# A change to a kernel

A Trainium2 kernel in Tile. Each change is traced through the code before it is run; then its result is given, and at the end why.

## The inputs

The reference program's inputs, by name, type and shape:

~~~text
x: float32 [4, 1024, 256]
ctx_1024: float32 [4, 77, 256]
L0_xattn_Wq: float32 [256, 1024]
L0_xattn_bq: float32 [1024]
L0_xattn_Wk: float32 [256, 1024]
L0_xattn_bk: float32 [1024]
L0_xattn_Wv: float32 [256, 1024]
L0_xattn_bv: float32 [1024]
L0_xattn_Wo: float32 [1024, 256]
L0_xattn_bo: float32 [256]
L0_xattn_gamma: float32 [256]
L0_xattn_beta: float32 [256]
L0_ffn_Wg: float32 [256, 32]
L0_ffn_W1: float32 [32, 256, 128]
L0_ffn_W2: float32 [32, 128, 256]
L0_ffn_W3: float32 [32, 256, 128]
L0_ffn_Ws1: float32 [256, 256]
L0_ffn_Ws2: float32 [256, 256]
L0_ffn_Ws3: float32 [256, 256]
~~~

## The kernel

This version passes the check below. Parts that the changes do not touch are left out, as marked.

~~~python
from contextlib import ExitStack, contextmanager
import concourse.bass as bass
import concourse.tile as tile
from concourse import mybir
from concourse.bass import ds
from concourse.masks import make_identity, make_upper_triangular
from concourse._compat import with_exitstack
F32 = mybir.dt.float32
I32 = mybir.dt.int32
U32 = mybir.dt.uint32
AF = mybir.ActivationFunctionType
ALU = mybir.AluOpType
AX = mybir.AxisListType
P = 128
NE = 32
NOSYNC = mybir.DependencyInfo(mybir.DependencyClass.NoSync, mybir.DependencyReason.DATA)
SYNC = mybir.DependencyInfo(mybir.DependencyClass.Sync, mybir.DependencyReason.DATA)
TOPK = 4
LINES = 33
PLACES = LINES * P
AUX = 16
@with_exitstack
# ... lines 23 to 45 left out
):
    nc = tc.nc
    T, D = x.shape
    B, SK, _ = cx.shape
    HD = Wq.shape[1]
    NH, DH = 16, 64
    NM = HD // P
    KC = D // P
    TB = 512
    NB = T // TB
    NC = TB // P
    HS = Ws1.shape[1]
    H = W1.shape[2]
    CAP = 4 * T * TOPK // NE
    NJ = T * TOPK // P + NE
    NA, BA = 48, 5
    NM_ = T * TOPK // P
    BE, BM = 3, NB - 2
    NE_ = NA + NE
    assert BE * TB * TOPK // P + NE <= NE_ and BM * TB * TOPK // P + NE <= NM_
    NR = 3
    NV = NR * NE
    RG = 8
    assert BA * TB * TOPK - NE * (P - 1) > (NA - 1) * P
    ROW = D + AUX
    IDX, CODE, WGT, OFF = D, D + TOPK, D + 2 * TOPK, D + 3 * TOPK
    NK = NC * TOPK
    KEYS = NH * SK
    KT = (KEYS + P - 1) // P
    GROUPS = ((0, 6), (6, 11), (11, 16))
    const = ctx.enter_context(tc.tile_pool(name="const", bufs=1))
    dram = ctx.enter_context(tc.tile_pool(name="dram", bufs=1, space=bass.MemoryType.DRAM))
    ps = ctx.enter_context(tc.tile_pool(name="ps", bufs=8, space=bass.MemoryType.PSUM))
    xr = dram.tile([NE * PLACES + P, ROW], F32, tag="xr", name="xr")
    ys = dram.tile([T * TOPK + NJ * P, D], F32, tag="ys", name="ys")
    def bank(name):
        return ps.tile([P, 512], F32, tag="bank", name=name)
    ident = const.tile([P, P], F32, name="ident")
    make_identity(nc, ident)
    tri = const.tile([P, P], F32, name="tri")
    make_upper_triangular(nc, tri, diag=False)
    ones = const.tile([P, P], F32, name="ones")
    nc.gpsimd.memset(ones, 1.0)
    neg_half = const.tile([P, NC], F32, name="neg_half")
    nc.gpsimd.memset(neg_half, -0.5)
    iota_e = const.tile([P, NE], F32, name="iota_e")
    nc.gpsimd.iota(iota_e, [[1, NE]], base=0, channel_multiplier=0, allow_small_or_imprecise_dtypes=True)
    iota_j = const.tile([NV, NJ - NA], F32, name="iota_j")
    nc.gpsimd.iota(iota_j, [[1, NJ - NA]], base=0, channel_multiplier=0, allow_small_or_imprecise_dtypes=True)
    iota_c = const.tile([P, T * TOPK // P], F32, name="iota_c")
# ... lines 96 to 102 left out
    iota_p = const.tile([P, 1], F32, name="iota_p")
    nc.gpsimd.iota(iota_p, [[0, 1]], base=0, channel_multiplier=1, allow_small_or_imprecise_dtypes=True)
    first_e = const.tile([NV, 1], F32, name="first_e")
    number = const.tile([NV, 1], F32, name="number")
# ... lines 107 to 116 left out
    y0 = [const.tile([P, NC, D], F32, name=f"y0_{b}") for b in range(NB)]
# ... lines 118 to 121 left out
    behind = const.tile([P, NJ - NA], F32, name="behind")
# ... lines 123 to 129 left out
    xnd = dram.tile([NB, P, KC, TB], F32, tag="xnd", name="xnd")
    scatters, early, sents = [], [], []
    late_stack, att_stack, bw_stack = ExitStack(), ExitStack(), ExitStack()
    shx = ctx.enter_context(tc.tile_pool(name="shx", bufs=1))
    rt = ctx.enter_context(tc.tile_pool(name="rt", bufs=3, side="right"))
    sm = ctx.enter_context(tc.tile_pool(name="sm", bufs=4, side="right"))
    late = late_stack.enter_context(tc.tile_pool(name="late", bufs=1, side="right"))
    bw = bw_stack.enter_context(tc.tile_pool(name="bw", bufs=1, reuse_waits="tile"))
    gamma_b = late.tile([P, D], F32, name="gamma_b")
    beta_b = late.tile([P, D], F32, name="beta_b")
    wg = late.tile([P, KC, NE], F32, name="wg")
    EW = KC * 2 * H + D
    SEQ = KC * KEYS + KT * D
    we = bw.tile([P, NE * EW], F32, name="we")
# ... lines 144 to 147 left out
    def load_experts(e0, e1, part):
        if part < 4:
            k, i = part // 2, part % 2
            src = (W1, W3)[i][e0:e1, k * P : (k + 1) * P, :].rearrange("e p h -> p e h")
            nc.sync.dma_start(experts[:, e0:e1, (2 * k + i) * H : (2 * k + i + 1) * H], src)
        else:
            nc.sync.dma_start(experts[:, e0:e1, KC * 2 * H :], W2[e0:e1].rearrange("e h d -> h e d"))
    parts, e0 = {}, 0
    for b in range(B):
        e1 = (b + 1) * SEQ // EW if b < B - 1 else -(-B * SEQ // EW)
        for part in range(5):
            parts[(b + 1) * (T // B) // P + 1 + part] = e0, e1, part
# ... lines 160 to 162 left out
    def load(blk):
        nc.sync.dma_start(y0[blk], x[blk * TB : (blk + 1) * TB, :].rearrange("(c p) d -> p c d", p=P))
        return y0[blk]
    def halves(b, k):
        f = KC * HD // 2 // k
        return [y0[b + i].rearrange("p c d -> p (c d)").rearrange("p (k f) -> p k f", f=f) for i in range(2)]
    runs = {}
    @contextmanager
    def as_written():
        block = nc.cur_bb.bb
        if block is not runs.get(None):
            runs.clear()
            runs[None] = block
        n0 = len(block.instructions)
        yield
        assert nc.cur_bb.bb is block
        kinds = {i.name: "row" for i in scatters} | {i.name: "result" for i in sents}
        for i in block.instructions[n0:]:
            kind = kinds.get(i.name)
            before, run, of = runs.get(i.engine, ([], [], None))
            if kind is None or kind != of:
                before, run = run, []
            for name in before:
                tc.add_manual_dep(i, name, NOSYNC, reason="as written")
            runs[i.engine] = before, run + [i.name], kind
    def rstd_of(mv, eps, name):
        ve = sm.tile([P, NC], F32, tag="ve", name=f"ve_{name}")
        nc.gpsimd.tensor_scalar_add(ve, mv[:, :, 1], eps)
        rs = sm.tile([P, NC], F32, tag="rs", name=f"rs_{name}")
        nc.gpsimd.tensor_tensor(rs, ve, neg_half, ALU.pow)
        return rs
    def stats(mv, c, src, name):
        st = sm.tile([P, nc.vector.BN_STATS_DIM], F32, tag="st", name=f"st_{name}")
        nc.vector.bn_stats(st, src)
        nc.vector.bn_aggr(mv[:, c, :], st)
    def shift(mv, rs, name):
        sh = sm.tile([P, NC], F32, tag="sh", name=f"sh_{name}")
        nc.vector.scalar_tensor_tensor(sh, mv[:, :, 0], -1.0, rs, ALU.mult, ALU.mult)
        return sh
    def normal(dst, src, rs, sh, c):
        nc.scalar.activation(dst, src, AF.Identity, bias=sh[:, c : c + 1], scale=rs[:, c : c + 1])
    def means(name):
        return sm.tile([P, NC, 2], F32, tag="mv", name=f"mv_{name}", bufs=6)
    xts, qbs, qTs, mvs, probs, sums, pTs, xns, xnTs, lgs, ohs, tops, rows, hTs, pfs = ({} for _ in range(15))
    cums = {0: late.tile([P, NC, NE], F32, tag="cum", name="cum_0", bufs=2)}
    nc.gpsimd.memset(cums[0][:, 0, :], 0.0)
    NT = NB * NC
    sxs, sgs = {}, {}
    ws13 = shx.tile([P, KC, 2, HS], F32, name="ws13")
    ws2 = shx.tile([P, HS // P, D], F32, name="ws2")
    def measure_in(blk):
        mvs[blk, 1] = means(f"1_{blk}")
        for c in range(NC):
            stats(mvs[blk, 1], c, xts[blk][:, c, :], f"1_{blk}_{c}")
    def scale_in(blk):
        mv = mvs.pop((blk, 1))
        mvs[blk, 1] = mv, rstd_of(mv, 1e-5, f"1_{blk}")
    def norm_in(blk):
        xt = xts[blk]
        mv, rs = mvs.pop((blk, 1))
        sh = shift(mv, rs, f"1_{blk}")
        qb = late.tile([P, NC, D], F32, tag="qb", name=f"qb_{blk}", bufs=3)
        for c in range(NC):
            normal(qb[:, c, :], xt[:, c, :], rs, sh, c)
        qbs[blk] = qb
        mvs[blk] = means(f"2_{blk}")
    def keep(blk, c0, c1):
        for c in range(c0, c1):
            nc.vector.tensor_tensor(y0[blk][:, c, :], xts[blk][:, c, :], beta_b, ALU.add)
    def turn_in(blk):
        qb = qbs[blk]
        qT = wkp.tile([P, KC, TB], F32, tag="qT", name=f"qT_{blk}")
        for k in range(KC):
            pt = bank(f"pqT_{blk}_{k}")
            for c in range(NC):
                nc.tensor.transpose(pt[:, c * P : (c + 1) * P], qb[:, c, k * P : (k + 1) * P], ident)
            nc.scalar.copy(qT[:, k, :], pt)
        qTs[blk] = qT
    def bias_in(blk):
        nc.gpsimd.memset(qTs[blk][0:1, 0, :], 1.0)
    def scores(t, g):
        b, blk, o = t * P // (T // B), t // NC, t % NC * P
        h0, h1 = GROUPS[g]
        if g == 0:
            p = wkp.tile([P, NH, SK], F32, tag="p", name=f"p_{t}")
            su = sm.tile([P, NH], F32, tag="su", name=f"su_{t}", bufs=2)
            mx = sm.tile([P, NH], F32, tag="mx", name=f"mx_{t}", bufs=2)
# ... lines 250 to 263 left out
    def soften(t, g, sv):
        h0, h1 = GROUPS[g]
        su, mx = sums[t]
        for h in range(h0, h1):
            nc.scalar.activation(
                probs[t][:, h, :],
                sv[:, h - h0, :],
                AF.Exp,
                bias=mx[:, h : h + 1],
                accum_out=su[:, h : h + 1],
            )
    def invert(t):
        su, _ = sums[t]
        nc.vector.reciprocal(su, su)
    def divide(t):
        p, (su, _) = probs[t], sums.pop(t)
        for h0, h1 in GROUPS:
            nc.gpsimd.tensor_tensor(
                p[:, h0:h1, :],
                p[:, h0:h1, :],
                su[:, h0:h1].unsqueeze(2).to_broadcast([P, h1 - h0, SK]),
                ALU.mult,
            )
    def turn_p(t, i):
        p = probs[t].rearrange("p h s -> p (h s)")
        if i == 0:
            pTs[t] = wkp.tile([P, KT, P], F32, tag="pT", name=f"pT_{t}")
# ... lines 291 to 299 left out
        if n == P:
            copy = nc.scalar.copy if i else nc.vector.tensor_copy
            copy(pT[:, c0 : c0 + len(cs), :].rearrange("k c q -> k (c q)"), pp[:, : len(cs) * P])
        else:
            m = (len(cs) - 1) * P
            nc.scalar.copy(pT[:, c0 : KT - 1, :].rearrange("k c q -> k (c q)"), pp[:, :m])
            nc.scalar.copy(pT[:n, KT - 1, :], pp[:n, m : m + P])
            probs.pop(t)
    def output(t):
        b = t * P // (T // B)
        pT = pTs.pop(t)
        po = bank(f"po_{t}")
        for i in range(KT):
            n = min(P, KEYS - i * P)
            nc.tensor.matmul(
                po[:, :D], pT[:n, i, :], vo[b][:n, i, :], start=(i == 0), stop=(i == KT - 1)
            )
        return po
    def residual(t, po):
        blk, c = t // NC, t % NC
        qb = qbs[blk]
        nc.vector.tensor_tensor(qb[:, c, :], po[:, :D], qb[:, c, :], ALU.add)
        stats(mvs[blk], c, qb[:, c, :], f"2_{t}")
    def measure_out(blk, c0, c1):
        mv = mvs[blk]
        ve = sm.tile([P, NC], F32, tag="ve", name=f"ve_2_{blk}_{c0}")
        nc.gpsimd.tensor_scalar_add(ve[:, c0:c1], mv[:, c0:c1, 1], 1e-3)
        if c0 == 0:
            mvs[blk, 2] = sm.tile([P, NC], F32, tag="rs2", name=f"rs_2_{blk}", bufs=2)
        nc.gpsimd.tensor_tensor(mvs[blk, 2][:, c0:c1], ve[:, c0:c1], neg_half[:, c0:c1], ALU.pow)
# ... lines 330 to 343 left out
    def measure_ffn(blk):
        mv = mvs.pop((blk, 3))
        mvs[blk, 3] = mv, rstd_of(mv, 1e-5, f"3_{blk}")
    def norm_ffn(blk):
        y = y0[blk]
        mv3, rs3 = mvs.pop((blk, 3))
        sh = shift(mv3, rs3, f"3_{blk}")
        xn = rt.tile([P, NC, ROW], F32, tag="xn", name=f"xn_{blk}")
        for c in range(NC):
            normal(xn[:, c, :D], y[:, c, :], rs3, sh, c)
        xns[blk] = xn
    def turn_ffn(blk):
        xn = xns[blk]
        xnT = lt2.tile([P, KC, TB], F32, tag="xnT", name=f"xnT_{blk}", bufs=2)
        for k in range(KC):
            pt = bank(f"pxn_{blk}_{k}")
            for c in range(NC):
                nc.tensor.transpose(pt[:, c * P : (c + 1) * P], xn[:, c, k * P : (k + 1) * P], ident)
            nc.scalar.copy(xnT[:, k, :], pt)
        if blk < NB - 2:
            nc.sync.dma_start(xnd[blk], xnT)
        else:
            sxs[blk] = xnT
        xnTs[blk] = xnT
    def gate(blk):
        xnT = xnTs.pop(blk)
        lg = bank(f"lg_{blk}")
        for k in range(KC):
            for c in range(NC):
                nc.tensor.matmul(
                    lg[c * NE : (c + 1) * NE, :P],
                    wg[:, k, :],
                    xnT[:, k, c * P : (c + 1) * P],
                    start=(k == 0),
                    stop=(k == KC - 1),
                    tile_position=(0, c * NE),
                )
        lgs[blk] = lg
    def turn_gate(blk):
        pr = sm.tile([P, NC, NE], F32, tag="pr", name=f"pr_{blk}", bufs=2)
        flat = pr.rearrange("p c e -> p (c e)")
        nc.scalar.copy(flat, lgs.pop(blk)[:, :P])
        lt = bank(f"lt_{blk}")
        nc.tensor.transpose(lt[:, :P], flat, ident)
        lgs[blk] = lt, pr
    def chances(blk):
        lt, pr = lgs.pop(blk)
        lv = lt[:, : NC * NE].rearrange("p (c e) -> p c e", e=NE)
        mx = sm.tile([P, NC], F32, tag="rmx", name=f"rmx_{blk}", bufs=2)
        nc.vector.tensor_reduce(mx, lv, AX.X, ALU.max)
        nc.vector.tensor_tensor(pr, lv, mx.unsqueeze(2).to_broadcast([P, NC, NE]), ALU.subtract)
        lgs[blk] = pr
    def powers(blk):
        nc.scalar.activation(lgs[blk], lgs[blk], AF.Exp)
    def choose(blk):
        pr = lgs.pop(blk)
        su = sm.tile([P, NC], F32, tag="rsu", name=f"rsu_{blk}", bufs=2)
        top = sm.tile([P, NC, 8], F32, tag="top", name=f"top_{blk}", bufs=2)
        ti = sm.tile([P, NC, 8], U32, tag="ti", name=f"ti_{blk}", bufs=2)
        for c in range(NC):
            nc.vector.max(top[:, c, :], pr[:, c, :])
            nc.vector.max_index(ti[:, c, :], top[:, c, :], pr[:, c, :])
        nc.vector.tensor_reduce(su, pr, AX.X, ALU.add)
        nc.vector.reciprocal(su, su)
        wt = sm.tile([P, NC, TOPK], F32, tag="wt", name=f"wt_{blk}", bufs=2)
        nc.vector.tensor_tensor(
            wt, top[:, :, :TOPK], su.unsqueeze(2).to_broadcast([P, NC, TOPK]), ALU.mult
        )
        idx = sm.tile([P, NK], F32, tag="idx", name=f"idx_{blk}", bufs=2)
        nc.vector.tensor_copy(idx.rearrange("p (c k) -> p c k", k=TOPK), ti[:, :, :TOPK])
        tops[blk] = wt, idx
    def mark(blk):
        _, idx = tops[blk]
        oh = lt2.tile([P, NK, NE], F32, tag="oh", name=f"oh_{blk}")
        nc.vector.tensor_tensor(
            oh,
            iota_e.unsqueeze(1).to_broadcast([P, NK, NE]),
            idx.unsqueeze(2).to_broadcast([P, NK, NE]),
            ALU.is_equal,
        )
        mask = sm.tile([P, NC, NE], F32, tag="mask", name=f"mask_{blk}", bufs=1)
        nc.vector.tensor_reduce(mask, oh.rearrange("p (c k) e -> p c e k", k=TOPK), AX.X, ALU.add)
        cums[blk + 1] = late.tile([P, NC, NE], F32, tag="cum", name=f"cum_{blk + 1}", bufs=2)
        for c in range(NC):
            to = cums[blk][:, c + 1, :] if c < NC - 1 else cums[blk + 1][:, 0, :]
            nc.vector.tensor_tensor(to, cums[blk][:, c, :], mask[:, c, :], ALU.add)
        ohs[blk] = oh, mask
    def count(blk):
        _, mask = ohs[blk]
        pf = bank(f"pf_{blk}")
        for w, m in ((tri, mask), (ones, cums.pop(blk))):
            nc.tensor.matmul(
                pf[:, : NC * NE], w, m.rearrange("p c e -> p (c e)"), start=(w is tri), stop=(w is ones)
            )
        pfs[blk] = pf
    def place(blk):
        oh, _ = ohs.pop(blk)
        (wt, idx), xn = tops.pop(blk), xns[blk]
        pos = sm.tile([P, NK], F32, tag="pos", name=f"pos_{blk}", bufs=2)
        pf = pfs.pop(blk)
        fours = [a.rearrange("p (c k) -> p c k", k=TOPK) for a in (idx, iota_c[:, blk * NK : (blk + 1) * NK], pos)]
        nc.gpsimd.tensor_copy(xn[:, :, IDX : IDX + TOPK], fours[0])
        nc.gpsimd.tensor_copy(xn[:, :, CODE : CODE + TOPK], fours[1])
        nc.gpsimd.memset(xn[:, :, OFF:], 0.0)
        oh4 = oh.rearrange("p (c k) e -> p c k e", k=TOPK)
        nc.vector.tensor_tensor(
            oh4,
            oh4,
            pf[:, : NC * NE].rearrange("p (c e) -> p c e", e=NE).unsqueeze(2).to_broadcast([P, NC, TOPK, NE]),
            ALU.mult,
        )
        nc.vector.tensor_reduce(pos, oh, AX.X, ALU.add)
        row = sm.tile([P, NK], I32, tag="row", name=f"row_{blk}", bufs=2)
        nc.vector.scalar_tensor_tensor(row, idx, float(PLACES), pos, ALU.mult, ALU.add)
        nc.vector.scalar_tensor_tensor(
            xn[:, :, WGT : WGT + TOPK], fours[2], float(CAP), wt, ALU.is_lt, ALU.mult
        )
        rows[blk] = row
    def send(blk, i0, i1):
        row, xn = rows[blk], xns[blk]
        for i in range(i0, i1):
            c = i // TOPK
            sct = nc.gpsimd.indirect_dma_start(
                out=xr,
                out_offset=bass.IndirectOffsetOnAxis(ap=row[:, i : i + 1], axis=0),
                in_=xn[:, c, :],
                in_offset=None,
            )
            tc.declare_no_dep(sct.ins, group="rows", reason="distinct rows")
            tc.add_to_no_dep_group("rows", sct.ins)
            scatters.append(sct.ins)
            if blk < BA:
                early.append(sct.ins)
            else:
                tc.declare_no_dep(sct.ins, group="firsts", reason="distinct rows")
                tc.add_to_no_dep_group("lates", sct.ins)
    def fetch_shared(blk, engine):
        sxs[blk] = sxp.tile([P, KC, TB], F32, tag="sx", name=f"sx_{blk}")
        engine.dma_start(sxs[blk], xnd[blk])
    def shared_in(blk, f, act):
        if f == 0:
            hTs[blk] = hs.tile([P, HS // P, TB], F32, tag="hT", name=f"hT_{blk}")
        xnT = sxs[blk]
        ph = [bank(f"ph{i}_{blk}_{f}") for i in range(2)]
        for i in range(2):
            for k in range(KC):
                nc.tensor.matmul(
                    ph[i],
                    ws13[:, k, i, f * P : (f + 1) * P],
                    xnT[:, k, :],
                    start=(k == 0),
                    stop=(k == KC - 1),
                )
        sg = hs.tile([P, TB], F32, tag="sg", name=f"sg_{blk}_{f}", bufs=2)
        nc.scalar.activation(sg, ph[0], act, scale=0.5 if act == AF.Tanh else 1.0)
        sgs[blk, f] = sg, ph, act
    def shared_mid(blk, f):
        sg, ph, act = sgs.pop((blk, f))
        if act == AF.Silu:
            nc.vector.tensor_tensor(hTs[blk][:, f, :], ph[1], sg, ALU.mult)
        else:
            nc.vector.scalar_tensor_tensor(sg, sg, 1.0, ph[0], ALU.add, ALU.mult)
            nc.vector.scalar_tensor_tensor(hTs[blk][:, f, :], sg, 0.5, ph[1], ALU.mult, ALU.mult)
    def shared_out(blk):
        hT = hTs[blk]
        for c2 in range(NC // 2):
            pz = bank(f"pz_{blk}_{c2}")
            for c in range(2):
                for f in range(HS // P):
                    nc.tensor.matmul(
                        pz[:, c * D : (c + 1) * D],
                        hT[:, f, (2 * c2 + c) * P : (2 * c2 + c + 1) * P],
                        ws2[:, f, :],
                        start=(f == 0),
                        stop=(f == HS // P - 1),
                    )
            sgs[blk, 2 + c2] = pz
    def shared_add(blk, then=None):
        for c2 in range(NC // 2):
            pz = sgs.pop((blk, 2 + c2))
            yv = y0[blk][:, 2 * c2 : 2 * c2 + 2, :].rearrange("p c d -> p (c d)")
            nc.vector.tensor_tensor(yv, pz, yv, ALU.add)
            if then:
                then(2 * blk + c2)
    bounds = sm.tile([P, NR + 1, NE], F32, tag="bounds", name="bounds", bufs=1)
    nc.gpsimd.memset(bounds, 0.0)
    pairs = {}
    def pairs_of(which, blk, pool=sm):
        pairs[which] = pool.tile([P, NR, NE], F32, tag=f"pairs_{which}", name=f"pairs_{which}", bufs=1)
        nc.vector.tensor_copy(pairs[which], cums[blk][:, 0, :].unsqueeze(1).to_broadcast([P, NR, NE]))
    with tc.tile_pool(name="prep", bufs=1) as prep:
        c_sb = prep.tile([P, NM, D], F32, tag="cw", name="c_sb")[:SK, :B, :]
        nc.sync.dma_start(c_sb, cx.rearrange("b s d -> s b d"))
        brows = prep.tile([NM + KC, P], F32, name="brows")
        nc.scalar.dma_start(brows[:NM, :], bv.rearrange("o (m p) -> (o m) p", p=P))
        nc.scalar.dma_start(brows[NM:, :], bo.rearrange("(k p) -> k p", p=P))
        wv = halves(1, 1)
        QF = HD // 4
        for q in range(4):
            for k in range(KC):
                (nc.scalar if q % 2 else nc.sync).dma_start(
                    wv[k][:, 0, q * QF : (q + 1) * QF], Wv[k * P : (k + 1) * P, q * QF : (q + 1) * QF]
                )
        wo = halves(3, NM // 2)
        for i in range(2):
            nc.sync.dma_start(wo[i], Wo[i * HD // 2 : (i + 1) * HD // 2, :].rearrange("(m p) f -> p m f", p=P))
        bk_s = prep.tile([P, NM], F32, name="bk_s")
        nc.scalar.dma_start(bk_s, bk)
        bq_s = prep.tile([P, NM], F32, name="bq_s")
        nc.scalar.dma_start(bq_s, bq)
        wk = halves(5, 1)
        for k in range(KC):
            nc.scalar.dma_start(wk[k][:, 0, :], Wk[k * P : (k + 1) * P, :])
        xts[0] = load(0)
        wq = prep.tile([P, KC, HD], F32, name="wq")
        nc.sync.dma_start(wq, Wq.rearrange("(k p) f -> p k f", p=P))
        nc.scalar.dma_start(beta_b, beta.partition_broadcast(P))
        nc.scalar.dma_start(gamma_b, gamma.partition_broadcast(P))
        nc.scalar.dma_start(wg, Wg.rearrange("(k p) e -> p k e", p=P))
        def headed(w, bias, name):
            dst = prep.tile([P, NM, B * SK], F32, tag="kv", name=name)
            for m in range(NM):
                pk = bank(f"p{name}_{m}")
                for k in range(KC):
                    nc.tensor.matmul(
                        pk[:, : B * SK],
                        w[k][:, 0, m * P : (m + 1) * P],
                        cT[:, k, :],
                        start=(k == 0),
                        stop=(k == KC - 1),
                    )
                if m % 2:
                    nc.scalar.activation(
                        dst[:, m, :], pk[:, : B * SK], AF.Identity, bias=bias[:, m : m + 1]
                    )
                else:
                    nc.vector.tensor_scalar_add(dst[:, m, :], pk[:, : B * SK], bias[:, m : m + 1])
            return dst
        def products(left, right, name):
            for m in range(NM):
                for k in range(KC):
                    for j in range(2):
                        r = slice(j * DH, (j + 1) * DH)
                        h = 2 * m + j
                        pm = bank(f"p{name}_{m}_{k}_{j}")
                        nc.tensor.matmul(
                            pm[:, : B * SK],
                            left[m // 4][r, m % 4, k * P : (k + 1) * P],
                            right[r, m, :],
                            start=True,
                            stop=True,
                        )
                        dst = mq[:, :, k, h * SK : (h + 1) * SK]
                        yield h, k, dst, pm[:, : B * SK].rearrange("p (b s) -> p b s", b=B)
        with as_written():
            cT = prep.tile([P, KC, B * SK], F32, name="cT")
            for k in range(KC):
                pt = bank(f"pcT_{k}")
                for b in range(B):
                    nc.tensor.transpose(
                        pt[:, b * SK : (b + 1) * SK], c_sb[:, b, k * P : (k + 1) * P], ident[:SK, :SK]
                    )
                nc.vector.tensor_copy(cT[:, k, :], pt[:, : B * SK])
            bvo_s = prep.tile([P, NM + KC], F32, name="bvo_s")
            pt = bank("pbias")
            nc.tensor.transpose(pt[:, : NM + KC], brows, ident[: NM + KC, : NM + KC])
            nc.vector.tensor_copy(bvo_s, pt[:, : NM + KC])
            bv_s, bo_s = bvo_s[:, :NM], bvo_s[:, NM:]
            vT = headed(wv, bv_s, "vT")
            for h, k, dst, src in products(wo, vT, "vo"):
                if h == 0:
                    nc.vector.tensor_scalar_add(dst, src, bo_s[:, k : k + 1])
                elif h % 2:
                    nc.scalar.copy(dst, src)
                else:
                    nc.vector.tensor_copy(dst, src)
            for b in range(B):
                for c0 in range(0, KT, 2):
                    pt = bank(f"pvo_{b}_{c0}")
                    for c in range(c0, c0 + 2):
                        n = min(P, KEYS - c * P)
                        for k in range(KC):
                            o = (c - c0) * D + k * P
                            nc.tensor.transpose(pt[:n, o : o + P], mq[:, b, k, c * P : c * P + n], ident)
                    copy = nc.scalar.copy if c0 % 4 else nc.vector.tensor_copy
                    if c0 == 2:
                        (lambda: measure_in(0), lambda: norm_in(0), lambda: keep(0, 0, 2), lambda: keep(0, 2, 4))[b]()
                    if b == 0 and c0 == 4:
                        scale_in(0)
                    if n == P:
                        copy(vo[b][:, c0 : c0 + 2, :].rearrange("s c d -> s (c d)"), pt)
                    else:
                        copy(vo[b][:, c0, :], pt[:, :D])
                        copy(vo[b][:n, c0 + 1, :], pt[:n, D:])
            wqT = prep.tile([P, NM, D], F32, tag="cw", name="wqT")
# ... lines 639 to 655 left out
            for h, k, dst, src in products([wqT[:, :4], wqT[:, 4:]], kT, "m"):
                if h % 2:
                    nc.scalar.copy(dst, src)
                else:
                    nc.vector.tensor_copy(dst, src)
    wkp = att_stack.enter_context(tc.tile_pool(name="wkp", bufs=2))
    lt2 = late_stack.enter_context(tc.tile_pool(name="late2", bufs=1, side="right"))
# ... lines 663 to 665 left out
    with as_written():
# ... lines 667 to 744 left out
        sxs[0] = late.tile([P, NC, D], F32, tag="qb", name="sx_0", bufs=3)
# ... lines 746 to 749 left out
        def sends(n):
            for blk, i in left[:n]:
                send(blk, i, i + 1)
            del left[:n]
# ... lines 754 to 772 left out
    hs = hs_stack.enter_context(tc.tile_pool(name="hs", bufs=1))
    tb = hs_stack.enter_context(tc.tile_pool(name="tb", bufs=1))
    tabs = {}
    e_col = tb.tile([NV, P], F32, name="e_col")
    k_a = tb.tile([NV, 1], F32, name="k_a")
    lo, hi = (tb.tile([NV, 1], F32, name=n) for n in ("lo", "hi"))
    tri_in = tb.tile([NV, NV], F32, name="tri_in")
    same = tb.tile([NV, NR, NE], F32, tag="t1", name="same")
    def tables(which, n):
        def small(name, dt=F32):
            return tb.tile([NV, 1], dt, tag=name, name=f"{name}_{which}")
        def wide(name, p=NV, dt=F32):
            return tb.tile([p, n], dt, tag=f"{name}_{which}" if p != NV else name, name=f"{name}_{which}")
        first = which == "a"
        def counted(name, of, up, dst):
            p_cnt = bank(f"p_cnt_{name}")
            nc.tensor.matmul(
                p_cnt[:NV, 0:1], of.rearrange("p i e -> p (i e)"), ones[:, 0:1], start=True, stop=True
            )
            n_up = small("n_up", I32)
            nc.vector.tensor_scalar_add(n_up, p_cnt[:NV, 0:1], float(up))
            n_sh = small("n_sh", I32)
            nc.vector.tensor_single_scalar(n_sh, n_up, 7, op=ALU.logical_shift_right)
            nc.vector.tensor_copy(dst, n_sh)
            return p_cnt
        nt, off, all_ = small("nt"), small("off"), small("all")
        till = small("till")
        if first:
# ... lines 801 to 811 left out
            nc.vector.tensor_tensor(till, hi, all_, ALU.min)
        else:
            p_cnt = counted("z", pairs["z"], P - 1, all_)
            most = small("most")
# ... lines 816 to 822 left out
        nc.tensor.matmul(p_end[:NV, 0:1], tri_in, nt, start=True, stop=True)
        end, start, base = small("end"), small("start"), small("base")
        nc.vector.tensor_copy(end, p_end[:NV, 0:1])
        nc.vector.tensor_tensor(start, end, nt, ALU.subtract)
        if first:
            nc.vector.tensor_scalar(start, start, float(NA), None, ALU.min)
            nc.vector.tensor_scalar(end, end, float(NA), None, ALU.min)
            nc.vector.tensor_tensor(nt, end, start, ALU.subtract)
        nc.vector.tensor_tensor(base, start, off, ALU.subtract)
        yield
# ... lines 833 to 837 left out
        nc.vector.tensor_scalar(oj, iota_j[:, :n], start, None, ALU.is_ge)
        nc.vector.tensor_scalar(t1, iota_j[:, :n], end, None, ALU.is_ge)
        nc.vector.tensor_tensor(oj, oj, t1, ALU.subtract)
        nc.vector.tensor_scalar(t2, iota_j[:, :n], base, float(P), ALU.subtract, ALU.mult)
# ... lines 842 to 863 left out
        if not first:
            p_n = bank("p_n")
            nc.tensor.matmul(p_n[0:1, 0:1], nt, ones[:NV, 0:1], start=True, stop=True)
            n_i = tb.tile([1, 1], I32, name="n_i")
            nc.vector.tensor_scalar(n_i, p_n[0:1, 0:1], float(RG - 1 + NA - NM_), 0.0, ALU.add, ALU.max)
            n_more = tb.tile([1, 1], I32, name="n_more")
# ... lines 870 to 872 left out
    with as_written():
# ... lines 874 to 876 left out
        choose(y)
        shared_in(y, 0, AF.Tanh)
        norm_ffn(z)
        mark(y)
        sends(7)
        shared_mid(y, 0)
        next(ta)
        shared_in(y, 1, AF.Tanh)
        turn_ffn(z)
        count(y)
# ... lines 887 to 894 left out
        next(ta)
        shared_mid(y, 1)
        shared_in(0, 0, AF.Silu)
        choose(z)
        shared_out(y)
        next(ta)
        mark(z)
        shared_mid(0, 0)
        shared_in(0, 1, AF.Silu)
        count(z)
        pairs_of("z", NB, tb)
# ... lines 906 to 908 left out
        left += [(z, i) for i in range(NK)]
        shared_mid(0, 1)
        shared_in(z, 0, AF.Silu)
        shared_add(y)
        shared_out(0)
        shared_mid(z, 0)
        shared_in(z, 1, AF.Silu)
        shared_add(0)
        shared_mid(z, 1)
        sends(20)
        assert not left
        shared_out(z)
        shared_add(z)
    late_stack.close()
    sxp = ctx.enter_context(tc.tile_pool(name="sxp", bufs=3, side="right"))
    def registers(table, j0, engine, most):
        _, vals = nc.values_load_multi_w_load_instructions(
            table[0:1, j0 : j0 + RG],
            engines=[engine],
            min_val=0,
            max_val=most,
            skip_runtime_bounds_check_because="whole numbers by their making",
        )
        return vals
    bp_stack = ExitStack()
    bp = bp_stack.enter_context(tc.tile_pool(name="bp", bufs=2, reuse_waits="tile"))
    ev, groups = [], {}
    def table(j):
        return (*tabs["a"], j) if j < NA else (*tabs["z"], j - NA)
    def fetch(j):
        g = bp.tile([P, RG, ROW], F32, tag="g", name=f"g_{j}")
        r_tab, e_tab, _, _, jt = table(j)
        for i, r in enumerate(registers(r_tab, jt, mybir.EngineType.SP, NE * PLACES)):
            got = nc.sync.dma_start(g[:, i, :], xr[ds(r, P), :])
            for x in early if j < NA else scatters:
                tc.add_manual_dep(got.ins, x.name, SYNC, reason="reads what was scattered")
            if j < NA:
                tc.declare_no_dep(got.ins, group="lates", reason="distinct rows")
                tc.add_to_no_dep_group("firsts", got.ins)
        ev.extend(registers(e_tab, jt, mybir.EngineType.PE, NE - 1))
        groups[j // RG] = [g]
    def find(j, step):
        n = groups[j // RG]
        g = n[0]
        _, _, e_all, again, jt = table(j)
        if step == 0:
            eq = bp.tile([P, RG, TOPK], F32, tag="eq", name=f"eq_{j}")
            nc.vector.tensor_tensor(
                eq,
                g[:, :, IDX : IDX + TOPK],
                e_all[:, jt : jt + RG].unsqueeze(2).to_broadcast([P, RG, TOPK]),
                ALU.is_equal,
            )
            n += [eq, None]
            if again is not None:
                none_ = bp.tile([P, RG], F32, tag="none_", name=f"none_{j}")
                nc.vector.tensor_tensor(none_, g[:, :, OFF], again[:, jt : jt + RG], ALU.max)
                n[2] = none_
        elif step == 1:
            cw = bp.tile([P, RG, 2, TOPK], F32, tag="cw", name=f"cw_{j}")
            nc.vector.tensor_tensor(
                cw,
                g[:, :, CODE : CODE + 2 * TOPK].rearrange("p g (i k) -> p g i k", k=TOPK),
                n[1].unsqueeze(2).to_broadcast([P, RG, 2, TOPK]),
                ALU.mult,
            )
            own = bp.tile([P, RG, 2], F32, tag="own", name=f"own_{j}")
            nc.vector.tensor_reduce(own, cw, AX.X, ALU.add)
            n.append(own)
        else:
            place_ = bp.tile([P, RG], I32, tag="place", name=f"place_{j}")
            if n[2] is None:
                nc.vector.tensor_copy(place_, n[3][:, :, 0])
            else:
                far = bp.tile([P, RG], F32, tag="far", name=f"far_{j}")
                nc.vector.tensor_tensor(far, behind[:, jt : jt + RG], n[3][:, :, 0], ALU.subtract)
                nc.vector.tensor_tensor(far, far, n[2], ALU.mult)
                nc.vector.tensor_tensor(place_, n[3][:, :, 0], far, ALU.add)
            n.append(place_)
    def expert_in(j, _):
        g = groups[j // RG][0]
        pt = bank(f"pgT_{j}")
        for k in range(KC):
            nc.tensor.transpose(pt[:, k * P : (k + 1) * P], g[:, j % RG, k * P : (k + 1) * P], ident)
        gT = bp.tile([P, KC, P], F32, tag="gT", name=f"gT_{j}")
        nc.vector.tensor_copy(gT.rearrange("p k t -> p (k t)"), pt[:, :D])
        return gT
    def expert_mid(j, gT):
        ph = bank(f"peh_{j}")
        for k in range(KC):
            nc.tensor.matmul(
                ph[:, : 2 * H],
                gT[:, k, :],
                we[:, ds(ev[j] * EW + k * 2 * H, 2 * H)],
                start=(k == 0),
                stop=(k == KC - 1),
            )
        h = bp.tile([P, H], F32, tag="h", name=f"h_{j}")
        nc.scalar.activation(h, ph[:, :H], AF.Silu)
        nc.vector.tensor_tensor(h, ph[:, H : 2 * H], h, ALU.mult)
        return h
    def expert_turn(j, h):
        pt = bank(f"phT_{j}")
        nc.tensor.transpose(pt[:, :P], h, ident)
        hT = bp.tile([P, P], F32, tag="ehT", name=f"ehT_{j}")
        nc.scalar.copy(hT, pt[:, :P])
        return hT
    def expert_out(j, hT):
        if j in (NE_, NM_) and j not in upto:
            assert len(sents) == j
            upto[j] = list(sents)
        py = bank(f"py_{j}")
        nc.tensor.matmul(py[:, :D], hT, we[:, ds(ev[j] * EW + KC * 2 * H, D)], start=True, stop=True)
        y = bp.tile([P, D], F32, tag="y", name=f"y_{j}", bufs=6)
        own, place_ = groups[j // RG][3:]
        i = j % RG
        nc.scalar.activation(y, py[:, :D], AF.Identity, scale=own[:, i, 1:2])
        sent = nc.gpsimd.indirect_dma_start(
            out=ys,
            out_offset=bass.IndirectOffsetOnAxis(ap=place_[:, i : i + 1], axis=0),
            in_=y,
            in_offset=None,
        )
        tc.declare_no_dep(sent.ins, group="results", reason="distinct places")
        tc.add_to_no_dep_group("results", sent.ins)
        for j0 in (NE_, NM_):
            if j >= j0:
                tc.declare_no_dep(sent.ins, group=f"takes {j0}", reason="distinct places")
                tc.add_to_no_dep_group(f"results {j0}", sent.ins)
        sents.append(sent.ins)
    ysp = ys[: T * TOPK, :].rearrange("(b p k) d -> b p k d", p=P, k=TOPK)
    upto, taken = {}, {}
    def take(i):
        g = rt.tile([P, NC, ROW], F32, tag="xn", name=f"gx_{i}")
        g = g.rearrange("p c r -> p (c r)")[:, : TOPK * D].rearrange("p (k d) -> p k d", k=TOPK)
        got = nc.sync.dma_start(g, ysp[i])
        j0 = NE_ if i < BE * NC else NM_
        if j0 not in upto:
            assert len(sents) == j0
            upto[j0] = list(sents)
        for x in upto[j0]:
            tc.add_manual_dep(got.ins, x.name, SYNC, reason="reads what was scattered")
        tc.declare_no_dep(got.ins, group=f"results {j0}", reason="distinct places")
        tc.add_to_no_dep_group(f"takes {j0}", got.ins)
        taken[i] = g
    def add_taken(i, step, end):
        g, yv = taken[i], y0[i // NC][:, i % NC, :]
        if step == 0:
            nc.vector.tensor_tensor(g[:, :2, :], g[:, :2, :], g[:, 2:, :], ALU.add)
        else:
            nc.vector.tensor_tensor(yv, yv, g[:, step - 1, :], ALU.add)
        if step == TOPK // 2 and i + 3 < end:
            take(i + 3)
    HC = NC // 2
    def store(hb, engine=nc.scalar):
        blk, c0 = hb // 2, hb % 2 * HC
        r0 = hb * HC * P
        engine.dma_start(
            out[r0 : r0 + HC * P, :].rearrange("(c p) d -> p c d", p=P), y0[blk][:, c0 : c0 + HC, :]
        )
    steps = [expert_in, expert_mid, expert_turn, expert_out]
    made = {}
    BL = BM - 1
    adds, adds_l = (
        [(i, step) for i in range(i0 * NC, i1 * NC) for step in range(1 + TOPK // 2)] for i0, i1 in ((0, BE), (BE, BL))
    )
    with as_written():
        fetch(0)
        fetch_shared(1, nc.sync)
        for j in range(NM_ + len(steps)):
            if j % RG == 1 and j + RG - 1 <= NM_:
                fetch(j + RG - 1)
            if j in (4 * RG + 4, 5 * RG + 4, 6 * RG + 4):
                fetch_shared(j // RG - 2, nc.sync)
            if j == NE_ + 3:
                for i in range(3):
                    take(i)
            for i, step in enumerate(steps):
                jj = j - i
                if 0 <= jj < NM_:
                    made[jj, i + 1] = step(jj, made.pop((jj, i), None))
            if j in (2, 5, 8, 11):
                next(tz)
            for blk, j0 in ((1, 3), (2, NM_)):
                if j == j0:
                    shared_in(blk, 0, AF.Silu)
                if j == j0 + 1:
                    shared_mid(blk, 0)
                    shared_in(blk, 1, AF.Silu)
                if j == j0 + 2:
                    shared_mid(blk, 1)
            if j == 6:
                shared_out(1)
            if j == 7:
                shared_add(1)
            if NE_ + 8 <= j < NM_:
                for i, step in adds[:1]:
                    add_taken(i, step, BE * NC)
                    if step == TOPK // 2 and i % HC == 0 and HC <= i <= 2 * NC:
                        store(i // HC - 1, nc.sync)
                del adds[:1]
            if j < NM_ and j % RG in (0, 1, 2):
                find(j // RG * RG, j % RG)
            if j == NM_ - 2 * RG:
                more = {
                    e: nc.values_load(
                        tabs["more"],
                        engines=[e],
                        min_val=0,
                        max_val=(NJ - NM_) // RG,
                        skip_runtime_bounds_check_because="at most as many tiles as are laid out",
                    )
                    for e in mybir.ALL_ENGINES
                }
                tc.switch_hint(more, (NJ - NM_) // RG + 1, label="more")
            if j == NM_ + 2:
                fetch_shared(5, nc.scalar)
    assert not adds
    ahead = groups[NM_ // RG][0]
    for n in tc.Switch(more, (NJ - NM_) // RG + 1, hint="more"):
        end = NM_ + n * RG
        groups.clear(), made.clear()
        adds = list(adds_l)
        groups[NM_ // RG] = [ahead]
        del ev[NM_ + RG :]
        with as_written():
            for i in range(3):
                take(BE * NC + i)
            for j in range(NM_, end + len(steps)):
                if j % RG == 1 and j + RG - 1 < end:
                    fetch(j + RG - 1)
                for i, step in enumerate(steps):
                    jj = j - i
                    if NM_ <= jj < end:
                        made[jj, i + 1] = step(jj, made.pop((jj, i), None))
                if j < end and j % RG in (0, 1, 2):
                    find(j // RG * RG, j % RG)
                if j == end:
                    shared_out(2)
                if j == end + 1:
                    shared_add(2)
                if j >= NM_ + 6:
                    for i, step in adds[: 1 + j % 2]:
                        add_taken(i, step, BL * NC)
                    del adds[: 1 + j % 2]
            for i, step in adds:
                add_taken(i, step, BL * NC)
    bp_stack.close()
    hs_stack.close()
    bw_stack.close()
    hs = ctx.enter_context(tc.tile_pool(name="hs2", bufs=2))
    tl = ctx.enter_context(tc.tile_pool(name="tl", bufs=6))
    ysk = ys[: T * TOPK, :].rearrange("(b c p k) d -> b p c k d", c=HC, p=P, k=TOPK)
    def gather(hb):
        blk, c0 = hb // 2, hb % 2 * HC
        g = tl.tile([P, HC, TOPK, D], F32, tag="gy", name=f"gy_{hb}")
        got = nc.sync.dma_start(g, ysk[hb])
        for x in sents:
            tc.add_manual_dep(got.ins, x.name, SYNC, reason="reads what was scattered")
        return hb, g
    def gathered(hb, g):
        blk, c0 = hb // 2, hb % 2 * HC
        y = y0[blk][:, c0 : c0 + HC, :]
        nc.vector.tensor_tensor(g[:, :, :2, :], g[:, :, :2, :], g[:, :, 2:, :], ALU.add)
        nc.vector.tensor_tensor(y, y, g[:, :, 0, :], ALU.add)
        nc.vector.tensor_tensor(y, y, g[:, :, 1, :], ALU.add)
    with as_written():
        come = {hb: gather(hb) for hb in (12, 13, 14, 15, 10, 11)}
        shared_in(3, 0, AF.Silu)
        shared_in(3, 1, AF.Silu)
        shared_mid(3, 0)
        store(4)
        shared_mid(3, 1)
        shared_in(4, 0, AF.Silu)
        store(5)
        shared_out(3)
        gathered(*come[12])
        store(12)
        shared_mid(4, 0)
        shared_in(4, 1, AF.Silu)
        shared_add(3, store)
        gathered(*come[13])
        store(13)
        shared_mid(4, 1)
        shared_in(5, 0, AF.Silu)
        shared_out(4)
        gathered(*come[14])
        store(14)
        shared_mid(5, 0)
        shared_in(5, 1, AF.Silu)
        shared_add(4, store)
        gathered(*come[15])
        shared_mid(5, 1)
        store(15)
        gathered(*come[10])
        shared_out(5)
        gathered(*come[11])
        shared_add(5, store)
_OUT = ((4, 1024, 256), "float32")
def kernel(**inputs):
    import numpy as _np
    import concourse.bacc as _bacc
    import concourse.tile as _tile
    from concourse import mybir as _mybir
    from concourse.bass_utils import run_bass_kernel_spmd as _run
    given = {k: _np.asarray(a) for k, a in inputs.items()}
    att, ffn = "L0_xattn_", "L0_ffn_"
    def columns(a):
        return a.reshape(-1, P).T
    laid = {
        "x": given["x"].reshape(-1, given["x"].shape[-1]),
        "ctx": given["ctx_1024"],
        "Wq": given[att + "Wq"],
        "bq": columns(given[att + "bq"]),
        "Wk": given[att + "Wk"],
        "bk": columns(given[att + "bk"]),
        "Wv": given[att + "Wv"],
        "bv": given[att + "bv"].reshape(1, -1),
        "Wo": given[att + "Wo"],
        "bo": given[att + "bo"],
        "gamma": given[att + "gamma"],
        "beta": given[att + "beta"],
        "Wg": given[ffn + "Wg"],
        "W1": given[ffn + "W1"],
        "W2": given[ffn + "W2"],
        "W3": given[ffn + "W3"],
        "Ws1": given[ffn + "Ws1"],
        "Ws2": given[ffn + "Ws2"],
        "Ws3": given[ffn + "Ws3"],
    }
    nc = _bacc.Bacc("TRN2", target_bir_lowering=False, num_devices=1)
    arrays, args = {}, []
    for name, a in laid.items():
        a = _np.ascontiguousarray(a)
        arrays[f"in_{name}"] = a
        args.append(nc.dram_tensor(f"in_{name}", a.shape, _mybir.dt.from_np(a.dtype), kind="ExternalInput").ap())
    shape, dtype = _OUT
    o = nc.dram_tensor(
        "out_0", (shape[0] * shape[1], shape[2]), _mybir.dt.from_np(_np.dtype(dtype)), kind="ExternalOutput"
    )
    args.append(o.ap())
    with _tile.TileContext(nc) as tc:
        kernel_body(tc, *args)
    r = _run(nc, [arrays], core_ids=[0])
    return r.results[0]["out_0"].reshape(shape)
~~~

## The check

Each version is built for the chip and then run in the instruction-level simulator with its race detector on. The run must end, and the outputs must be finite and agree with the reference within bounds. A version can fail by a data race, a semaphore race, a deadlock, NaN or inf, wrong values, a read of memory that it has not written, or a refusal by the build. The simulator fills memory that was never written with NaN and refuses most reads of bytes that still belong to an earlier tile. Tile gives a tile its slot at its first write; tiles of one tag take their slots in the order in which the code first writes them, while other ready work may be reordered; a deadlock over slots is found when the kernel is built.

## Change 1, to the kernel above

~~~diff
--- before.py
+++ after.py
@@ -1145,8 +1145,16 @@
                     find(j // RG * RG, j % RG)
                 if j == end:
                     shared_out(2)
+                    shared_in(3, 0, AF.Silu)
                 if j == end + 1:
                     shared_add(2)
+                    shared_mid(3, 0)
+                    shared_in(3, 1, AF.Silu)
+                if j == end + 2:
+                    shared_mid(3, 1)
+                if j == end + 3:
+                    shared_out(3)
+                    shared_add(3)
                 if j >= NM_ + 6:
                     for i, step in adds[: 1 + j % 2]:
                         add_taken(i, step, BL * NC)
@@ -1174,31 +1182,25 @@
         nc.vector.tensor_tensor(y, y, g[:, :, 1, :], ALU.add)
     with as_written():
         come = {hb: gather(hb) for hb in (12, 13, 14, 15, 10, 11)}
-        shared_in(3, 0, AF.Silu)
-        shared_in(3, 1, AF.Silu)
-        shared_mid(3, 0)
-        store(4)
-        shared_mid(3, 1)
         shared_in(4, 0, AF.Silu)
-        store(5)
-        shared_out(3)
+        shared_in(4, 1, AF.Silu)
+        shared_mid(4, 0)
+        for hb in range(4, 8):
+            store(hb)
         gathered(*come[12])
+        shared_in(5, 0, AF.Silu)
+        shared_mid(4, 1)
         store(12)
-        shared_mid(4, 0)
-        shared_in(4, 1, AF.Silu)
-        shared_add(3, store)
+        shared_out(4)
         gathered(*come[13])
         store(13)
-        shared_mid(4, 1)
-        shared_in(5, 0, AF.Silu)
-        shared_out(4)
+        shared_mid(5, 0)
+        shared_in(5, 1, AF.Silu)
         gathered(*come[14])
         store(14)
-        shared_mid(5, 0)
-        shared_in(5, 1, AF.Silu)
         shared_add(4, store)
+        shared_mid(5, 1)
         gathered(*come[15])
-        shared_mid(5, 1)
         store(15)
         gathered(*come[10])
         shared_out(5)
~~~

### Trace

1. The hunks in order.
 - Switch, `j == end`: adds `shared_in(3, 0, AF.Silu)`. It touches `sxs[3]`, `ws13`, two `bank` tiles and tag `sg` (2 bufs) of `hs`, and names `hT_3` (tag `hT`, 1 buf).
 - `j == end + 1`: adds `shared_mid(3, 0)` and `shared_in(3, 1, ...)`. This is the first write of `hT_3`.
 - `j == end + 2`: `shared_mid(3, 1)`.
 - `j == end + 3`: `shared_out(3)` (two banks) and `shared_add(3)` (into `y0[3]`), with no store.
 - Tail: every block 3 call is dropped, blocks 4 and 5 are reordered (pool `hs2`, tags `hT` and `sg`), and stores 4 to 7 are grouped.

2. Are all four branches reached? The loop is `range(NM_, end + len(steps))` with four steps, so j runs to `end + 3`. Here T is 4096, so NM_ = 4096*4/128 = 128, NJ = 160, and n runs 0 to 4. For n = 0, end = 128 and j = 128..131. For n = 2, end = 144 and the last j is 147. For n = 4, end = 160 and the last j is 163. Each case performs in, mid/in, mid, out/add exactly once.

3. Who writes `sxs[3]`? `if j in (4 * RG + 4, 5 * RG + 4, 6 * RG + 4): fetch_shared(j // RG - 2, nc.sync)` gives j = 36, 44, 52 and blocks 2, 3, 4. Block 3 therefore loads before the Switch. `sxp` has three slots: blocks 1, 2, 3 fill them, block 4 takes block 1's, and block 5 at j = 130 takes block 2's after `shared_in(2, 1)` of j = 129. Nothing takes block 3's slot. The load reads `xnd[3]`, stored by `turn_ffn` since 3 < NB - 2 = 6. `shared_in` does not pop `sxs`, so all five traced cases find the tile.

4. Python state across cases: `sgs[3, f]` is set by `shared_in` and popped by `shared_mid`; keys (3, 2) and (3, 3) are set by `shared_out` and popped by `shared_add`. Each case leaves them empty. `hTs[3]` is rebound per case. `hTs[2]` is never popped, so every case can trace `shared_out(2)`.

5. Can `hT_3` get its slot? `hs` has `bufs=1` and the slot holds `hT_2`, written at j = 129 and 130 of the main loop. Its readers are the matmuls of `shared_out(2)` inside each case. In a case these come at `j == end`, and the first write of `hT_3` is `shared_mid(3, 0)` at `end + 1`. Within one case the readers precede the writer, so the DVE write waits for PE work that does not need it back.

6. Across cases there is a harder question: case 0 hands the slot of `hT_2` to `hT_3`, yet cases 1 to 4, traced later, still read `hT_2`. If the release waited for every case's reader, case 0 could never write `hT_3`, and the build would report a deadlock. The printed kernel has the same situation with `ahead`. Tag `g` has two bufs. `fetch(128)` runs at j = 121, and `ahead = groups[NM_ // RG][0]`. In case 3, `fetch(136)` takes the slot of `g_120` and `fetch(144)` at j = 137 needs the slot of `ahead`. Case 4 then reads `ahead` again through `groups[NM_ // RG] = [ahead]`. So a tile made outside is freed inside one case and read in a later sibling.

7. That analogy has one difference: `bp` is opened with `reuse_waits="tile"`, `hs` is not. The name speaks of which waits a reuse takes rather than of when a slot is free, but no printed line settles it. The risk of a build deadlock stays, though only as a possibility. At run time only one case executes, so overwritten bytes of `hT_2` are not read by a sibling.

8. Does `sg` block? `sg_2_0` and `sg_2_1` are last read by `shared_mid(2, 0)` and `shared_mid(2, 1)`, at j = 129 and 130, before the Switch. `sg_3_0` and `sg_3_1` take those two slots. No wait points forward.

9. PSUM banks, eight slots. At `end` the expert steps open and drain theirs, then `pz_2` holds two and `ph_3_0` two. At `end + 1` the experts open two more, for at most six, before `shared_add(2)` and `shared_mid(3, 0)` empty what is left of the four. Then `ph_3_1` takes two, emptied at `end + 2`; `pz_3` takes two and is emptied at once. No wait on a bank points at a reader written later. In `pz`, two c groups share a bank but the f loop is inner, so each group closes before the next group's start. The Trainium skill warns that a start clears `has_written` for the whole bank; the first half is complete and only the bits go, so its data stays. Each `ph` group has its own bank and the whole 512 columns.

10. New operands: Silu reads PSUM on ACT into SBUF. `tensor_tensor(hTs[3][:, f, :], ph[1], sg, ALU.mult)` has one PSUM input and one SBUF input, legal on VectorE. `shared_add` likewise has `pz` in PSUM and `y0` in SBUF.

11. `y0[3]` has two adders: `shared_add(3)`, and `add_taken` for i = 12..15, since `adds_l` covers blocks 3 and 4 (BE = 3, BL = 5). Both are VectorE, in traced order with Tile's dependencies. In case 0 `j >= NM_ + 6` is never true, so all takes come after `shared_add(3)`; in case 4 the takes begin at j = 134, well before it. Addition in either order gives the same sum within rounding.

12. Stores: the main loop makes 0 to 3 (i = 2, 4, 6, 8). The tail makes 4 to 7 in the new loop, 12 to 15 singly, 8 and 9 from `shared_add(4, store)`, and 10 and 11 from `shared_add(5, store)`. All sixteen occur once. Stores 6 and 7 follow the Switch, where both adders of `y0[3]` have been traced, so the removed `shared_add(3, store)` loses nothing.

13. Tail order. `sg_4_0` and `sg_4_1` fill two slots; `sg_5_0` needs `shared_mid(4, 0)`, written before it; `sg_5_1` needs `shared_mid(4, 1)`, also before it. `hs2` gives two `hT` slots, for blocks 4 and 5. At `shared_in(5, 0)` live banks are `ph_4_1` and `ph_5_0`, four; later `ph_5_0` or `ph_5_1` with `pz_4`, at most six. `shared_out(4)` follows both mids of block 4, and `shared_out(5)` both of block 5.

14. Queues in the tail: ACT meets `store(12)` after `gathered(12)`, and `store(13)` before the activation of `sg_5_1`. Those stores wait only for VectorE adds and gathers that do not need later ACT work. VectorE's `shared_mid(4, 1)` may wait behind gather 12, while PE's `shared_in(5, 0)` does not. No cycle forms.

15. Leaving the Switch: `hs_stack.close()` comes after it, and `hs2` and `tl` open only after that. `hT_3` is last read by `shared_out(3)` within the case, and the tail uses only `sxs[4]` and `sxs[5]` from `sxp`. No stale use remains.

16. Forecast: the arithmetic, stores, banks and queues close. The riskiest new access is the write of `hT_3` into `hT_2`'s only slot inside a case. The line `groups[NM_ // RG] = [ahead]`, with `fetch(j + RG - 1)` reusing that tile's slot in cases 3 and 4, supports it. A build deadlock is the runner-up. A pass is expected.

Verdict before the run: it passes the check (chance of passing: 70 in 100).

### Result

The version deadlocked.

~~~text
DeadlockException: Deadlock detected!
Tile gx_15_8619 (needed by I-8620, InstDMACopy from kernel.py::1044) is waiting for a slot of tag 'xn' of pool 'rt' (bufs=3); all of that tag's slots are held by gx_12_8567, gx_13_8569, gx_14_8571.
Tile hT_3_8583 (needed by I-8594, InstTensorTensor from kernel.py::503) is waiting for a slot of tag 'hT' of pool 'hs' (bufs=1); all of that tag's slots are held by hT_2_8527.
If the tiles on a line above must be live at the same time, raise bufs= for their tag or give some of them another tag.
  line 1252, in kernel: with _tile.TileContext(nc) as tc:
~~~

## Trying a fix

Step 6 found the fault and let it go: `hT_3_8583` waits for the only slot of `hT`, held by `hT_2_8527` for later cases. `gx_15_8619` merely queues behind that VectorE write. The repair must supply bytes without a new slot; reusing the `hT_2` tile does.

~~~diff
--- before.py
+++ after.py
@@ -483,5 +483,5 @@
     def shared_in(blk, f, act):
         if f == 0:
-            hTs[blk] = hs.tile([P, HS // P, TB], F32, tag="hT", name=f"hT_{blk}")
+            hTs[blk] = hTs[2] if blk == 3 else hs.tile([P, HS // P, TB], F32, tag="hT", name=f"hT_{blk}")
         xnT = sxs[blk]
         ph = [bank(f"ph{i}_{blk}_{f}") for i in range(2)]
~~~

Block 3 now rewrites a tile already placed, so no slot is awaited; its VectorE writes wait only for the reads of `shared_out(2)` in the same case. Space does not grow, unlike with a second buffer. The `ahead` analogy failed because `g_144` can wait for `g_136` instead. The risk is dependencies between sibling cases, where one case's write precedes the next case's read in the text; `y0[2]` already has that shape. A pass is likely. Chance of passing: 83 in 100.

The patched version passed the check.

The pass confirms that the missing slot for `hT_3` stopped the build; it does not test the account of `g_144`, and the patched version was not run on a chip. The patch cures the fault and keeps the change. The forecast's "wait only for the reads" is false: `tensor_tensor(hTs[blk][:, f, :], ph[1], sg, ALU.mult)` also waits for its operands. `y0[2]` is a looser precedent: VectorE alone touches it inside the cases. Nor must a repair do without a new slot: the message also offers a larger `bufs=`, which would take more space, or another tag.

## Why change 1 failed

A slot becomes free only when every traced accessor of its tile has been ordered, sibling cases included. The readers come from `shared_out(2)`, which `for n in tc.Switch(...)` traces again in each case. Before the change no `hT` tile was first written inside the Switch: block 3 took its tile in the tail, from `hs2`.

On a chip. The build stops while the instructions are being ordered, so no program exists and nothing reaches a chip.

On a chip. The build stops while the instructions are being ordered, so no program exists and nothing reaches a chip.

The trace in hindsight. Step 6 asked the right question and closed it wrongly: "`fetch(144)` at j = 137 needs the slot of `ahead`". Tag `g` has two slots, and the last transpose of `g_136` is `expert_in(143)`, traced before `expert_in(144)`, the first reader of `g_144`. So `ahead` can be held through every case (likely; not run), and it proves no early release. Step 6 also misses that case 2, with `end` at 144, already runs `fetch(136)`.

Step 7 saw that the analogy differed, yet step 16 still rested the pass on it. Step 5 holds for one case only, and the answer for the others rested on step 6. Step 7's run-time argument, that only one case executes, does not bear on slot allocation at build.

Step 11 is also wrong on the takes: three of them open every case, so in case 0 it is the adds, not all takes, that follow `shared_add(3)`, and in case 4 it is the adds that begin at j = 134.

To carry over. When a change first writes a tile inside a Switch case, check whether its tag's slots are held by tiles made before the Switch that any case also accesses. If such tiles, accessed before the Switch and inside it, hold all the slots of the tag, they block the write at build time, although only one case would run.
